# A change to a kernel

A Trainium2 kernel in raw Bass for eight cores. Each change is traced through the code before it is run; then its result is given, and at the end why.

## The inputs

From the reference program:

~~~python
kernel_name = 'mk_adaln_d1_jaxref_r4_1ace7e'
~~~

The reference program's inputs, by name, type and shape, before any split over the cores:

~~~text
L0_attn_hidden_states: float32 [4, 512, 1024]
L0_attn_in_proj_w: float32 [1024, 4096]
L0_attn_conv_w: float32 [2048, 4]
L0_attn_conv_b: float32 [2048]
L0_attn_x_proj_w: float32 [96, 2048]
L0_attn_dt_proj_w: float32 [2048, 64]
L0_attn_dt_bias: float32 [2048]
L0_attn_A_log: float32 [2048, 16]
L0_attn_D_param: float32 [2048]
L0_attn_out_proj_w: float32 [1024, 2048]
L0_attn_dt_ln_w: float32 [64]
L0_attn_B_ln_w: float32 [16]
L0_attn_C_ln_w: float32 [16]
L0_ffn_W_res: float32 [16, 1024]
L0_ffn_W_pre: float32 [4, 1024]
L0_ffn_W_post: float32 [4, 1024]
L0_ffn_H_res_base: float32 [4, 4]
L0_ffn_H_pre_base: float32 [4]
L0_ffn_H_post_base: float32 [4]
L0_ffn_gate: float32 [1]
L0_ffn_W_branch: float32 [256, 256]
L0_c: float32 [4, 1024]
L0_wmod: float32 [1024, 6144]
~~~

## The kernel

This version passes the check below. Parts that the changes do not touch are left out, as marked.

~~~python
from contextlib import ExitStack
import concourse.bass as bass
from concourse import mybir
F32, F32R = mybir.dt.float32, mybir.dt.float32r
ALU = mybir.AluOpType
ACT = mybir.ActivationFunctionType
AX = mybir.AxisListType.X
CORES = 8
P = 128
B, L, H = 4, 512, 1024
DIN, N, K, R = 2048, 16, 4, 64
TM = B * L // CORES
T = 2 * TM
M0 = T - TM
TT, MT = T // P, TM // P
KH, KD = H // P, DIN // P
E = R + 2 * N
S, C = 4, 256
NL = S * S + 2 * S
# ... lines 20 to 39 stand in the diff
OUT_STEP = 2
PASSES = ((0, 0), (0, 1), (1, 0))
ON_PE = 3
BALANCE_ASK = 7
class Steps:
    def __init__(self, eng, sem):
        self.eng, self.sem, self.n = eng, sem, 0
    def mark(self, ins):
        ins.then_inc(self.sem, 1)
        self.n += 1
# ... lines 50 to 78 stand in the diff
        with ExitStack() as first:
            def part(name, shape):
                return first.enter_context(nc.sbuf_tensor(name, shape, F32R))
            hT_parts = [part(f"hT_part{i}", [P, KH, T]) for i in range(2)]
            pairs = [part(f"w_parts{i}", [P, 2, H]) for i in range(HEAD - 1)]
            part("x_proj_place", [P, KD // 2, TM])
# ... lines 85 to 95 stand in the diff
        tmp = sb("tmp", [P, 6, T])
# ... lines 97 to 105 stand in the diff
        dtb = sb("dtb", [P, KD])
        alog = sb("alog", [P, KD, N])
        dsc = sb("dsc", [P, KD])
        dpw = sb("dpw", [R, DIN])
# ... lines 110 to 116 stand in the diff
        wlg = sb("wlg", [P, KH, NL])
# ... lines 118 to 135 stand in the diff
        modw = [dt_sb[:, 4 * r:4 * r + 4].rearrange("p (i a) t -> p i (a t)", i=2) for r in range(4)]
        c_bc, c_th, junk = (tmp[:, 2 * i:2 * i + 2].rearrange("p a t -> p (a t)") for i in range(3))
        signs = [tmp[:, 2 * i:2 * i + 2].rearrange("p a t -> p (a t)") for i in range(2)]
        cacc, cth = [tmp[:, i] for i in range(2)], [tmp[:, 2 + i] for i in range(2)]
        e_, e1_, l_ = ([tmp[:, 2 * k + i] for i in range(2)] for k in range(3))
# ... lines 141 to 150 stand in the diff
            return wring[:, i % WR]
# ... lines 152 to 156 left out
        h2 = dt_sb[:, 4:8].rearrange("p (q a) t -> p q (a t)", q=MT)
# ... lines 158 to 168 stand in the diff
        Pb, Eb = (xc_sb[:, 9, 64 + 16 * i:64 + 16 * i + MT * 2 * S] for i in range(2))
# ... lines 170 to 174 left out
        def slot_in(prefix, ring, i):
            return s[f"{prefix}{i % ring}"], 16 * (i // ring + 1)
        @block.sync
        def _(sp):
# ... lines 179 to 183 left out
            def load_mod_cols(k):
                if k >= 4:
                    sp.wait_ge(s["modc_done"], k - 3)
                sp.dma_start(modw[k % 4], w_mod_cols[k]).then_inc(s[f"modw_in{k % 4}"], 16)
            def used(i):
                if i < W_Z:
                    return s["w_split"], i - W_X + 1
# ... lines 191 to 198 stand in the diff
                    sp.wait_ge(*used(i - WR))
                if i < W_MOD:
                    src = w_in[i].rearrange("p k c -> p (k c)")
                elif i < W_OUT:
                    src = w_mod[(i - W_MOD) // QUARTERS, (i - W_MOD) % QUARTERS]
                else:
                    src = w_out[i - W_OUT]
                sem, _ = slot_in("w_in", WR, i)
# ... lines 207 to 215 stand in the diff
            load_mod_cols(1)
# ... lines 217 to 229 left out
            for dst, src in later:
# ... lines 231 to 238 stand in the diff
            loaded = W_Z + WR
# ... lines 240 to 250 stand in the diff
            sp.dma_start(out[0], x1[:, 0]).then_inc(s["out_st"], 16)
            sp.wait_ge(s["out_ready"], ON_PE)
            sp.dma_start(out[1], x1[:, 1]).then_inc(s["out_st"], 16)
            sp.wait_ge(s["out_st"], 16 * MT)
        @block.tensor
        def _(pe):
# ... lines 257 to 290 left out
            for kt in range(HEAD, KD):
# ... lines 292 to 295 left out
                else:
                    ssm(2 * (kt - HEAD))
# ... lines 298 to 327 stand in the diff
                    pe.wait_ge(s["sum_done"], MT * (N * (g + 1) - 1) + tt + 1)
# ... lines 329 to 364 stand in the diff
                        mm = pe.matmul(ps[2 * tt + half][:], z_sb[:, kt, tt * P:(tt + 1) * P],
                                       wslot(W_OUT + kt)[:, half * 512:(half + 1) * 512], start=(kt == 0), stop=(kt == KD - 1))
                        if kt == KD - 1:
                            mm.then_inc(s["out_mm"], 1)
                if MT - 1 in tiles and kt < KD - 1:
# ... lines 370 to 384 stand in the diff
            for tt in range(MT):
                for kt in range(KD - GK, KD):
                    project_out(kt, [tt])
            for tt in range(MT):
                pe.wait_ge(s["h2_done"], tt + 1)
                for j in range(2):
                    bank = 4 + j
# ... lines 392 to 423 left out
        def _(act):
            own = Steps(act, s["act_own"])
# ... lines 426 to 462 left out
            act.activation(ssq[0:E, :], ps[6][0:E, :], ACT.Square).then_inc(s["ssq_done"], 1)
            act.wait_ge(s["ms_done"], 1)
            own.link(act.activation(ssq[0:E, :], ps[7][0:E, :], ACT.Ln))
            act.activation(ssq[0:E, :], ssq[0:E, :], ACT.Exp, scale=-0.5).then_inc(s["rstd_rms"], 1)
# ... lines 467 to 522 stand in the diff
                own.link(act.activation(sm[:, 1, tt:tt + 1], sm[:, 0, tt:tt + 1], ACT.Ln))
                act.activation(sm[:, 1, tt:tt + 1], sm[:, 1, tt:tt + 1], ACT.Exp, scale=-0.5).then_inc(s["rstd2_ready"], 1)
# ... lines 525 to 527 left out
                act.activation(sq_out, h2[:, tt], ACT.Square, accum_out=Lall[:, tt, NL:NL + 1]).then_inc(s["ssq2_done"], 1)
# ... lines 529 to 565 left out
        def _(pool):
            def split_w(kt):
                pool.wait_ge(s["w_high"], kt + 1)
                pool.tensor_tensor(w_parts(kt)[:, 1], wslot(W_X + kt), w_parts(kt)[:, 0].bitcast(F32), ALU.subtract).then_inc(s["w_split"], 1)
# ... lines 570 to 573 left out
                pool.tensor_tensor(hT_parts[1][:, k, :], hT[:, k, :], hT_parts[0][:, k, :].bitcast(F32), ALU.subtract).then_inc(s["hT_split"], 1)
# ... lines 575 to 578 left out
                    split_w(HEAD)
# ... lines 580 to 596 stand in the diff
            for tt in range(MT):
# ... lines 598 to 602 left out
                pool.tensor_tensor(yp[:, tt], yp[:, tt], rows[:, 3], ALU.mult).then_inc(s["pool_own"], 1)
# ... lines 604 to 606 left out
        def _(dve):
            own = Steps(dve, s["dve_own"])
            def ts(out_, in_, a, b_, op0, op1=None):
                return dve.tensor_scalar(out_, in_, a, b_, op0, op1) if op1 is not None else dve.tensor_scalar(out_, in_, a, None, op0)
            def newton(r, v, t):
                own.link(dve.tensor_tensor(t, r, r, ALU.mult))
                own.link(dve.tensor_tensor(t, t, v, ALU.mult))
# ... lines 614 to 619 stand in the diff
            dve.scalar_tensor_tensor(ccol[:, 1], ccol[:, 1], 1.0, ccol[:, 0], ALU.add, ALU.mult).then_inc(s["silu_c"], 1)
            for tt in range(TT):
                dve.wait_ge(s[f"x_in{tt}"], 16)
                for half in range(2):
                    ins = dve.bn_stats(st[:, tt, half, :], x4[:, tt, 512 * half:512 * half + 512])
# ... lines 625 to 650 left out
                dve.tensor_copy(w_parts(kt)[:, 0], wslot(W_X + kt)).then_inc(s["w_high"], 1)
# ... lines 652 to 655 left out
                dve.tensor_copy(hT_parts[0][:, k, :], hT[:, k, :]).then_inc(s["hT_high"], 1)
# ... lines 657 to 666 left out
            dve.wait_ge(s["conv_in"], 16 * 4)
# ... lines 668 to 674 stand in the diff
            own.link(ts(gcol[:, 3:4], gcol[:, 2:3], -1.0, 1.0, ALU.mult, ALU.add))
# ... lines 676 to 695 left out
            def softplus(kt, part):
                i = kt % 2
                if part == 0:
                    dve.wait_ge(s["l_ready"], kt + 1)
                    own.mark(dve.scalar_tensor_tensor(e1_[i], e1_[i], 1.0, e_[i], ALU.subtract, ALU.subtract))
                elif part == 1:
                    dve.wait_ge(s["dve_own"], own.n)
                    own.mark(dve.tensor_tensor(l_[i], l_[i], e1_[i], ALU.subtract))
# ... lines 704 to 730 stand in the diff
                    ins = dve.scalar_tensor_tensor(ysum(g, tt), ps[4 + tt][:], c, ysum(g, tt), ALU.mult, ALU.add)
                ins.then_inc(s["sum_done"], 1)
            def silu_z(g):
                dve.wait_ge(s["tanh_z"], g + 1)
                dve.scalar_tensor_tensor(zgroup(g), zth[:], 1.0, zgroup(g), ALU.add, ALU.mult).then_inc(s["z_silu"], 1)
# ... lines 736 to 747 left out
            def floor_row(r, sign, part, done):
# ... lines 749 to 753 left out
                dve.wait_ge(s["dve_own"], own.n)
                if part == 1:
                    own.mark(dve.scalar_tensor_tensor(g, g, -1.0, g, ALU.mult, ALU.max))
                elif part == 2:
# ... lines 758 to 778 stand in the diff
                if step:
# ... lines 780 to 783 left out
                scan(GK * step + 3)
# ... lines 785 to 797 stand in the diff
                    floor_row(0, signs[0], n - FLOOR_STEP, "ga_ready")
# ... lines 799 to 913 left out
def kernel(**inputs):
# ... lines 915 to 918 left out
    att = {k[len("L0_attn_"):]: v for k, v in a.items() if k.startswith("L0_attn_")}
# ... lines 920 to 925 stand in the diff
    averages[E] = EPS_RMS
    w_mod = a["L0_wmod"]
    shared = {
# ... lines 929 to 932 left out
        "x_proj": cols(att["x_proj_w"].T, KD),
# ... lines 934 to 939 stand in the diff
        "averages": averages,
# ... lines 941 to 949 left out
    halves = L // TM
    maps = []
    for core in range(CORES):
        b, half = divmod(core, halves)
# ... lines 954 to 960 stand in the diff
        own = {k: np.ascontiguousarray(v) for k, v in own.items()}
# ... lines 962 to 965 left out
    build(nc, out=out, **args)
    r = run(nc, maps, core_ids=list(range(CORES)))
    return np.concatenate([r.results[core]["out_y"].reshape(TM, H) for core in range(CORES)]).reshape(B, L, H)
~~~

## The check

Each version is built for the chip and then run in the instruction-level simulator with its race detector on. The run must end, and the outputs must be finite and agree with the reference within bounds. A version can fail by a data race, a semaphore race, a deadlock, NaN or inf, wrong values, a read of memory that it has not written, or a refusal by the build. The simulator fills memory that was never written with NaN and refuses most reads of bytes that still belong to an earlier tile.

## Change 1, to the kernel above

~~~diff
--- before.py
+++ after.py
@@ -20,20 +20,24 @@
 ITERS, REFRESH, TAU = 50, 16, 0.1
 EPS_LN, EPS_RMS, EPS_FFN = 1e-5, 1e-6, 1.1920929e-07
 G_MIN = 0.25
-A_LEAST = 1e-24
-RESET = 1e28
+OFF_DIAGONAL = -1e4
 GK = 4
 NG = KD // GK
 STEPS = NG * N
-HR, VR, UR, BR, WR = 6, 4, 8, 4, 5
+QN = 4
+QUADS = NG * N // QN
+UNITS = 4 * QUADS
+KR = P // 2
+HR, VR, UR, BR, WR, ER, AR = 8, 2, 8, 4, 5, 2, 2
 HEAD = 4
 EXTRA = 2
 OTHER_MOD = 8
 QUARTERS = 4
 W_X, W_Z, W_MOD, W_OUT = 0, KD, 2 * KD, 2 * KD + OTHER_MOD * QUARTERS
 W_ALL = W_OUT + KD
-DT_GAP = 3
-DT_LAG = 2
+Z_FIRST = 4
+EARLY_UNITS = 6
+MOD_STEP = 31
 GATE_STEP = 1
 TANH_STEP, SILU_STEP = 12, 15
 FLOOR_STEP = 4
@@ -50,29 +54,54 @@
     def link(self, ins):
         self.mark(ins)
         self.eng.wait_ge(self.sem, self.n)
-def z_units(step):
-    g, n = divmod(step, N)
-    first = 4 if g == 0 else GATE_STEP + 1
-    return [g * KD // 2 + n - first] if g < 2 and first <= n < first + KD // 2 else []
-def mod_units(step):
-    g, n = divmod(step, N)
-    after_z = GATE_STEP + 1 + KD // 2
-    early = N - after_z
-    if g == 1 and n >= after_z:
-        return [n - after_z]
-    i = early + 2 * (n - GATE_STEP - 1)
-    return [i, i + 1] if g == 2 and early <= i < OTHER_MOD * QUARTERS else []
-def dt_units(step):
-    g, n = divmod(step, N)
-    return [GK * (g + 1) + n // DT_GAP] if g + 1 < NG and n % DT_GAP == 0 and n < DT_GAP * GK else []
+def units_by(step):
+    if step < -1:
+        return QN
+    return EARLY_UNITS if step < 0 else min(UNITS, 8 + 56 * step // 47)
+def prefix_units(step):
+    return range(units_by(step - 1), units_by(step))
+def unit_place(k):
+    quad, i = divmod(k, 4)
+    g, q = divmod(quad, N // QN)
+    pair, tt = divmod(i, 2)
+    return quad, g, q, pair, tt
+def full_quads(step):
+    return [k // 4 for k in prefix_units(step) if k % 4 == 3]
+def z_halves(step):
+    halves = []
+    for kt in range(Z_FIRST, KD):
+        first = 1 + 12 * (kt - Z_FIRST) // 5
+        if first <= step <= first + 1:
+            halves.append((kt, step - first))
+    return halves
+def dt_step(kt):
+    c = kt - GK
+    return 2 * c if c < GK else 3 * c - 3
+def dt_units(step, lag=0):
+    return [kt for kt in range(GK, KD) if dt_step(kt) + lag == step]
+def u_units(step):
+    units = []
+    for kt in range(GK, KD):
+        g = kt // GK
+        free = N * (g - 1) + 1 + kt % GK if g >= 2 else 0
+        if max(dt_step(kt) + 3, free) == step:
+            units.append(kt)
+    return units
+def part_units(step):
+    m, odd = divmod(step - MOD_STEP, 2)
+    return [m] if 0 <= m < OTHER_MOD and not odd else []
+def sum_units(step):
+    return part_units(step - 1)
 def out_units(step):
     g, n = divmod(step, N)
     return [n - OUT_STEP] if g == NG - 1 and OUT_STEP <= n < OUT_STEP + KD - GK else []
 def loads_used(step):
-    return W_Z + sum(len(z_units(i)) + len(mod_units(i)) + len(out_units(i)) for i in range(step))
-def build(nc, x, ident, carry, c_row, c_cols, w_in, conv_w, conv_b, x_proj, dt_proj, dt_bias, A_log, D_param,
+    z = sum(half for i in range(step) for _, half in z_halves(i))
+    mod = sum(len(part_units(i)) for i in range(step))
+    return W_Z + Z_FIRST + z + mod * QUARTERS + sum(len(out_units(i)) for i in range(step))
+def build(nc, x, ident, carry, c_row, c_cols, w_in, conv_w, conv_b, x_proj, dt_proj, dt_bias, A_log, A_diag, D_param,
           w_out, ln_w, averages, w_mod_cols, w_mod, W_logits, bases, gate, W_branch, out):
-    b_rows = nc.dram_tensor("b_rows", (N, T), F32).ap()
+    b_rows = nc.dram_tensor("b_rows", (N, TM), F32).ap()
     with ExitStack() as ctx:
         def sb(name, shape):
             return ctx.enter_context(nc.sbuf_tensor(name, shape, F32))
@@ -85,11 +114,13 @@
             pairs.append(part(f"w_parts{HEAD - 1}", [P, 2, H]))
             part("xc_place", [P, HEAD, T])
             pairs += [part(f"w_parts{HEAD + i}", [P, 2, H]) for i in range(EXTRA)]
-        u_sb = sb("u_sb", [P, UR, T])
-        vy = sb("vy", [P, VR + 2 * MT, T])
-        hring = sb("hring", [P, HR, T])
+        u_sb = sb("u_sb", [P, UR, TM])
+        hring = sb("hring", [P, HR, TM])
+        vy = sb("vy", [P, 2 * VR + 2 * MT, T])
         zth = sb("zth", [P, GK, TM])
-        bbc = sb("bbc", [P, BR, T])
+        bbc = sb("bbc", [P, BR, TM])
+        a_diag = sb("a_diag", [P, AR, GK * QN * KR])
+        ering = sb("ering", [P, ER, 2 * QN * P])
         z_sb = sb("z_sb", [P, KD, TM])
         xc_sb = sb("xc_sb", [P, KD, T])
         dt_sb = sb("dt_sb", [P, KD, T])
@@ -97,9 +128,14 @@
         wring = sb("wring", [P, WR, H])
         hT = sb("hT", [P, KH, T])
         idn = sb("idn", [P, P])
-        flags = sb("flags", [P, 2])
+        flags = sb("flags", [P, 1])
+        corner = sb("corner", [P, P])
+        ones = sb("ones", [P, 1])
+        u_pre = sb("u_pre", [P, 2, TM])
+        h0_rows = sb("h0_rows", [P, T])
+        h0 = sb("h0", [P, QUADS, QN, GK])
         ccol = sb("ccol", [P, 2, KH])
-        ccb = sb("ccb", [P, KH, P])
+        ccb = sb("ccb", [P, KH, 32])
         modc = sb("modc", [P, 2, KH])
         cw = sb("cw", [P, KD, K])
         cb = sb("cb", [P, KD])
@@ -110,7 +146,7 @@
         lnw = sb("lnw", [E, 1])
         avg = sb("avg", [E + 1, E])
         nrm = sb("nrm", [E + 1, T])
-        ccm = sb("ccm", [P, MT, 2 * N])
+        ccm = sb("ccm", [P, TT, 2 * N])
         st = sb("st", [P, TT, 2, 6])
         mv = sb("mv", [P, TT, 2])
         sm = sb("sm", [P, 3, TT])
@@ -118,18 +154,21 @@
         base = sb("base", [P, NL])
         gcol = sb("gcol", [P, 4])
         wbr = sb("wbr", [P, C // P, C])
-        ps = [ctx.enter_context(nc.psum_tensor(f"bank{i}", [P, T], F32)) for i in range(6)]
+        x_pair = ctx.enter_context(nc.psum_tensor("x_pair", [P, 2, T], F32))
+        ps = [x_pair[:, i] for i in range(2)]
+        ps += [ctx.enter_context(nc.psum_tensor(f"bank{i}", [P, T], F32)) for i in range(2, 6)]
         pair = ctx.enter_context(nc.psum_tensor("bank_pair", [P, 2, T], F32))
         ps += [pair[:, i] for i in range(2)]
         c_ps = pair[:].rearrange("p a t -> p (a t)")
         names = """early_in conv_in later_in x_in0 x_in1 x_in2 x_in3 modw_in0 modw_in1 modw_in2 modw_in3 w_in0 w_in1 w_in2
-            w_in3 w_in4 mod_part out_used tanh_c silu_c rates gate_exp var_ready rstd_ready xn_done xn_turned hT_done modc_done
+            w_in3 w_in4 out_used tanh_c silu_c rates gate_exp var_ready rstd_ready xn_done xn_turned hT_done modc_done
             tail_cut x_proj_done tap_done conv_done tanh_done xc_done ssm_done ssq_done ms_done rstd_rms nrm_done
-            b_st c_turned c_done dt_mm l_ready dt_done u_done dt_ready b_in0 b_in1 b_in2 b_in3 da_ready v_ready
+            b_st c_turned c_done dt_mm l_ready dt_done u_done b_in0 b_in1 b_in2 b_in3 da_ready v_ready
             scan_done h_turned sum_done z_mm z_ev mod_mm mod_ev conv_w_ready tanh_z z_silu y_turned gate_read gate_done out_mm
             xres_in ga_ready gb_ready var2_ready rstd2_ready h2_done ssq2_done h2_turned h2_ev logit_mm logit_ev ask answer
             pre_diag pre_turned pre_ev branch_mm y_scaled x1_done mix_diag mix_mm out_ready out_st ccb_done
-            act_own pool_own dve_own w_high w_split hT_high hT_split""".split()
+            act_own pool_own dve_own a_in0 a_in1 a_ready s_done upre_done u_turned ut_ready dt_read x_mm parts_ready sum_mm
+            e_ready w_ready c_mm c_ev h0_mm h0_ready corner_done w_high w_split hT_high hT_split""".split()
         s = {n: ctx.enter_context(nc.semaphore(n)) for n in names}
         x4 = vy[:].rearrange("p (q a) t -> p q (a t)", q=TT)
         xn = xc_sb[:, KD // 2:KD].rearrange("p (q a) t -> p q (a t)", q=TT)
@@ -141,10 +180,18 @@
         rows = hT[:].rearrange("p (r a) t -> p r (a t)", r=4)
         xpw = z_sb[:, 0:KD * E // TM].rearrange("p a t -> p (a t)").rearrange("p (k e) -> p k e", e=E)
         ssq = tmp[0:E + 1, 4]
-        def vslot(i):
-            return vy[:, i % VR]
+        def vslot(step):
+            return vy[:, 2 * (step % VR):2 * (step % VR) + 2].rearrange("p a (b t) -> p (a b) t", t=TM)
         def ysum(g, tt):
-            return vy[:, VR + (g % 2) * MT + tt]
+            return vy[:, 2 * VR + (g % 2) * MT + tt]
+        def suffix(kt):
+            return xc_sb[:, kt, 0:M0]
+        def u_turned(kt):
+            return dt_sb[:, kt, 0:M0]
+        def rates_of(quad):
+            return a_diag[:, quad % AR].rearrange("p (j n c) -> p j n c", j=GK, n=QN)
+        def weighted(k):
+            return ering[:, k % ER].rearrange("p (j n d) -> p j n d", j=2, n=QN)
         def zgroup(g):
             return z_sb[:, GK * g:GK * g + GK]
         def wslot(i):
@@ -158,11 +205,12 @@
         h2T = dt_sb[:, 8:12].rearrange("p a (b t) -> p (a b) t", t=TM)
         prod = dt_sb[:, 12:14]
         preT = dt_sb[:, 12].rearrange("p (q c) -> p q c", q=MT)
-        sq_out = hring[:, 0:2].rearrange("p a t -> p (a t)")
-        yp = hring[:, 2:6].rearrange("p (q a) t -> p q (a t)", q=MT)
+        sq_out = hring[:, 0:4].rearrange("p a t -> p (a t)")
+        yp = ering
+        mod_parts = tmp[:, 0]
         gated = [t.rearrange("p (i a) t -> p i (a t)", i=S) for t in (vy[:, 0:8], xc_sb[:, 0:8])]
         diag = tmp[:].rearrange("p a (b c) -> p (a b) c", c=P)
-        xres = u_sb[:, 0:4].rearrange("p (q a) t -> p q (a t)", q=MT)
+        xres = a_diag
         Tb = xc_sb[:, 8, 0:MT * S * S]
         Kb, Zb = (ps[6 + i][:, 0:MT * S * S] for i in range(2))
         Ub, Vb, Mb, Sb_, ub, vb, lnu, lnv = (xc_sb[:, 9, 8 * i:8 * i + MT * S] for i in range(8))
@@ -191,8 +239,7 @@
                 if i < W_MOD:
                     return s["z_mm"], i - W_Z + 1
                 if i < W_OUT:
-                    m, q = divmod(i - W_MOD, QUARTERS)
-                    return (s["mod_mm"], m + 1) if q == QUARTERS - 1 else (s["mod_part"], m * (QUARTERS - 1) + q + 1)
+                    return s["mod_mm"], (i - W_MOD) // QUARTERS + 1
                 return s["out_used"], i - W_OUT + 1
             def load_w(i):
                 if i >= WR:
@@ -207,9 +254,14 @@
                 sp.dma_start(wslot(i), src).then_inc(sem, 16)
             def load_b(step):
                 if step >= BR:
-                    sp.wait_ge(s["v_ready"], GK * (step - BR + 1))
+                    sp.wait_ge(s["v_ready"], step - BR + 1)
                 sem, _ = slot_in("b_in", BR, step)
                 sp.dma_start(bbc[:, step % BR], b_rows[step % N].partition_broadcast(P)).then_inc(sem, 16)
+            def load_rates(quad):
+                if quad >= AR:
+                    sp.wait_ge(s["e_ready"], 4 * (quad - AR + 1))
+                sem, _ = slot_in("a_in", AR, quad)
+                sp.dma_start(a_diag[:, quad % AR], A_diag[quad]).then_inc(sem, 16)
             load_mod_cols(0)
             load_w(0)
             load_w(1)
@@ -231,8 +283,11 @@
                 sp.dma_start(dst, src).then_inc(s["later_in"], 16)
             for i in range(HEAD + 1, W_Z + WR):
                 load_w(i)
+            sp.wait_ge(s["x_proj_done"], KD)
+            for quad in range(AR):
+                load_rates(quad)
             sp.wait_ge(s["nrm_done"], 1)
-            sp.dma_start(b_rows, nrm[R:R + N, :]).then_inc(s["b_st"], 16)
+            sp.dma_start(b_rows, nrm[R:R + N, M0:T]).then_inc(s["b_st"], 16)
             sp.wait_ge(s["b_st"], 16)
             for step in range(BR):
                 load_b(step)
@@ -240,11 +295,15 @@
             for step in range(STEPS):
                 if step and step + BR - 1 < STEPS:
                     load_b(step + BR - 1)
+                for quad in full_quads(step - 4):
+                    if quad + AR < QUADS:
+                        load_rates(quad + AR)
                 while loaded < min(W_ALL, loads_used(step) + WR):
                     load_w(loaded)
                     loaded += 1
-                if step == (NG - 1) * N + 1:
-                    sp.dma_start(xres, x[TT - MT:TT].rearrange("q p h -> p q h")).then_inc(s["xres_in"], 16)
+                if step == (NG - 1) * N + 4:
+                    sp.wait_ge(s["e_ready"], UNITS)
+                    sp.dma_start(xres[:], x[TT - MT:TT].rearrange("q p h -> p q h")).then_inc(s["xres_in"], 16)
             for i in range(loaded, W_ALL):
                 load_w(i)
             sp.wait_ge(s["out_ready"], 1)
@@ -298,30 +357,111 @@
                     ssm(2 * (kt - HEAD) + 1)
             for kt in range(KD - 2, KD):
                 ssm(kt)
+            DT_BANK = [0, 1, 4, 5]
+            in_pair = []
+            in_mid = []
+            def pair_free():
+                if in_pair:
+                    pe.wait_ge(*in_pair.pop())
+            def mid_free():
+                if in_mid:
+                    pe.wait_ge(*in_mid.pop())
+            def early_z(kt):
+                pe.wait_ge(*slot_in("w_in", WR, W_Z + kt))
+                if kt >= 2:
+                    pe.wait_ge(s["z_ev"], kt - 1)
+                for k in range(KH):
+                    mm = pe.matmul(ps[2 + kt % 2][:, 0:TM], wslot(W_Z + kt)[:, k * P:(k + 1) * P], hT[:, k, M0:T],
+                                   start=(k == 0), stop=(k == KH - 1))
+                mm.then_inc(s["z_mm"], 1)
+            def dt_product(kt):
+                if kt >= GK:
+                    pair_free()
+                bank = DT_BANK[kt] if kt < GK else 0
+                pe.matmul(ps[bank][:], dpw[:, kt * P:(kt + 1) * P], nrm[0:R, :], start=True, stop=True).then_inc(s["dt_mm"], 1)
+                if kt >= GK:
+                    in_pair.append((s["dt_read"], kt + 1))
+            def turn_u(kt, dst):
+                pe.wait_ge(s["upre_done"], kt + 1)
+                for tt in range(MT):
+                    mm = pe.transpose(dst[:, tt * P:(tt + 1) * P], u_pre[:, kt % 2, tt * P:(tt + 1) * P], idn[:])
+                mm.then_inc(s["u_turned"], 1)
+            def exponents(k):
+                quad, g, q, half, tt = unit_place(k)
+                if k % 4 == 0:
+                    pe.wait_ge(s["a_ready"], quad + 1)
+                pe.wait_ge(s["s_done"], GK * g + 2 * half + 2)
+                pair_free()
+                for j in range(2):
+                    kt = GK * g + 2 * half + j
+                    for r in range(2):
+                        rows_ = slice(r * KR, (r + 1) * KR)
+                        mm = pe.matmul(ps[r][:, j * TM:(j + 1) * TM], suffix(kt)[rows_, tt * P:(tt + 1) * P],
+                                       rates_of(quad)[rows_, 2 * half + j], start=True, stop=True)
+                mm.then_inc(s["x_mm"], 1)
+                in_pair.append((s["e_ready"], k + 1))
+            def contract(k):
+                quad, g, q, half, tt = unit_place(k)
+                pe.wait_ge(s["w_ready"], k + 1)
+                if k % 4 == 0 and quad:
+                    pe.wait_ge(s["c_ev"], quad)
+                for j in range(2):
+                    lo = 32 * (2 * half + j)
+                    mm = pe.matmul(ps[2][lo:lo + 32, :], ccm[:, tt, :], weighted(k)[:, j], start=(tt == 0), stop=(tt == 1))
+                mm.then_inc(s["c_mm"], 1)
+            def pick_h0(quad):
+                q = quad % (N // QN)
+                pe.wait_ge(s["c_ev"], quad + 1)
+                mid_free()
+                for i in range(QN):
+                    n = QN * q + i
+                    mm = pe.matmul(ps[3][:, TM + i * GK:TM + (i + 1) * GK], h0_rows[:, i * P:(i + 1) * P], idn[:, n::32],
+                                   start=True, stop=True)
+                mm.then_inc(s["h0_mm"], 1)
+                in_mid.append((s["h0_ready"], quad + 1))
+            early_z(0)
             pe.wait_ge(s["ssq_done"], 1)
             pe.matmul(ps[7][0:E, :], avg[:], ssq, start=True, stop=True).then_inc(s["ms_done"], 1)
+            early_z(1)
             pe.wait_ge(s["nrm_done"], 1)
-            def dt_product(kt):
-                if kt >= 2:
-                    pe.wait_ge(s["dt_done"], kt - 1)
-                pe.matmul(ps[kt % 2][:], dpw[:, kt * P:(kt + 1) * P], nrm[0:R, :], start=True, stop=True).then_inc(s["dt_mm"], 1)
-            dt_product(0)
-            for tt in range(MT):
-                mm = pe.transpose(ps[3][:, tt * 2 * N:(tt + 1) * 2 * N], nrm[R:E, M0 + tt * P:M0 + (tt + 1) * P], idn[R:E, R:E])
+            for kt in range(GK):
+                dt_product(kt)
+            for tt in range(TT):
+                mm = pe.transpose(ps[7][:, tt * 2 * N:(tt + 1) * 2 * N], nrm[R:E, tt * P:(tt + 1) * P], idn[R:E, R:E])
             mm.then_inc(s["c_turned"], 1)
-            for kt in range(1, GK):
-                dt_product(kt)
+            early_z(2)
+            for kt in range(2):
+                turn_u(kt, ps[6][:, kt * TM:(kt + 1) * TM])
+            pe.wait_ge(s["dt_read"], 2)
+            exponents(0)
+            early_z(3)
+            exponents(1)
+            pe.wait_ge(s["c_done"], 2)
+            for kt in range(2, GK):
+                turn_u(kt, ps[7][:, (kt - 2) * TM:(kt - 1) * TM])
+            exponents(2)
+            pe.wait_ge(s["z_ev"], Z_FIRST)
+            contract(0)
+            exponents(3)
+            contract(1)
+            exponents(4)
+            contract(2)
+            exponents(5)
+            contract(3)
+            pick_h0(0)
             def turn_h(step):
                 pe.wait_ge(s["scan_done"], GK * (step + 1))
                 for tt in range(MT):
                     if step:
                         pe.wait_ge(s["sum_done"], MT * (step - 1) + tt + 1)
                     g, n = divmod(step, N)
+                    if step == 0:
+                        pe.wait_ge(s["dt_read"], GK)
                     if n == 0 and g:
                         pe.wait_ge(s["gate_read"], GK * (MT * (g - 1) + tt + 1))
                     for j in range(GK):
                         mm = pe.transpose(ps[4 + tt][:, j * P:(j + 1) * P],
-                                          hring[:, (GK * step + j) % HR, M0 + tt * P:M0 + (tt + 1) * P], idn[:])
+                                          hring[:, (GK * step + j) % HR, tt * P:(tt + 1) * P], idn[:])
                     mm.then_inc(s["h_turned"], 1)
             def turn_y(g):
                 for tt in range(MT):
@@ -329,36 +469,41 @@
                     for j in range(GK):
                         mm = pe.transpose(ps[4 + tt][:, j * P:(j + 1) * P], ysum(g, tt)[:, j * P:(j + 1) * P], idn[:])
                     mm.then_inc(s["y_turned"], 1)
-            def project_z(kt):
-                pe.wait_ge(*slot_in("w_in", WR, W_Z + kt))
-                if kt >= 2:
-                    pe.wait_ge(s["z_ev"], kt - 1)
-                elif kt == 1:
-                    pe.wait_ge(s["c_done"], 1)
-                for k in range(KH):
-                    mm = pe.matmul(ps[2 + kt % 2][:, 0:TM], wslot(W_Z + kt)[:, k * P:(k + 1) * P], hT[:, k, M0:T],
+            def project_z(kt, half):
+                if half == 0:
+                    pe.wait_ge(*slot_in("w_in", WR, W_Z + kt))
+                mid_free()
+                for k in range(half * KH // 2, (half + 1) * KH // 2):
+                    mm = pe.matmul(ps[3][:, 0:TM], wslot(W_Z + kt)[:, k * P:(k + 1) * P], hT[:, k, M0:T],
                                    start=(k == 0), stop=(k == KH - 1))
-                mm.then_inc(s["z_mm"], 1)
-            def mod_rows(i):
-                m, q = divmod(i, QUARTERS)
-                if q == 0:
-                    if m == 0:
-                        pe.wait_ge(s["ccb_done"], 1)
-                    if m < 2:
-                        pe.wait_ge(s["z_ev"], KD)
-                    else:
-                        pe.wait_ge(s["mod_ev"], m - 1)
-                pe.wait_ge(*slot_in("w_in", WR, W_MOD + i))
+                if half == 1:
+                    mm.then_inc(s["z_mm"], 1)
+                    in_mid.append((s["z_ev"], kt + 1))
+            def mod_part(m):
+                if m == 0:
+                    pe.wait_ge(s["ccb_done"], 1)
+                for i in range(QUARTERS):
+                    pe.wait_ge(*slot_in("w_in", WR, W_MOD + QUARTERS * m + i))
+                pair_free()
                 for a in range(KH // QUARTERS):
-                    k = q * (KH // QUARTERS) + a
-                    mm = pe.matmul(ps[2 + m % 2][:], ccb[:, k, :], wslot(W_MOD + i)[:, a * 512:(a + 1) * 512], start=(k == 0), stop=(k == KH - 1))
-                mm.then_inc(s["mod_mm" if q == QUARTERS - 1 else "mod_part"], 1)
+                    for i in range(QUARTERS):
+                        k = i * (KH // QUARTERS) + a
+                        mm = pe.matmul(ps[0][32 * i:32 * i + 32, :], ccb[:, k, :], wslot(W_MOD + QUARTERS * m + i)[:, a * 512:(a + 1) * 512],
+                                       start=(a == 0), stop=(a == KH // QUARTERS - 1))
+                mm.then_inc(s["mod_mm"], 1)
+                in_pair.append((s["parts_ready"], m + 1))
+            def mod_sum(m):
+                if m == 0:
+                    pe.wait_ge(s["corner_done"], 4)
+                pair_free()
+                pe.matmul(ps[0][:], corner[:], mod_parts, start=True, stop=True).then_inc(s["sum_mm"], 1)
+                in_pair.append((s["mod_ev"], m + 1))
             def project_out(kt, tiles):
                 pe.wait_ge(*slot_in("w_in", WR, W_OUT + kt))
                 if kt == 0:
-                    pe.wait_ge(s["dt_done"], KD)
-                    pe.wait_ge(s["z_ev"], KD)
-                    pe.wait_ge(s["mod_ev"], OTHER_MOD)
+                    pe.wait_ge(s["h0_ready"], QUADS)
+                    pair_free()
+                    mid_free()
                 for tt in tiles:
                     pe.wait_ge(s["gate_done"], MT * (kt // GK) + tt + 1)
                     for half in range(2):
@@ -370,15 +515,31 @@
                     mm.then_inc(s["out_used"], 1)
             for step in range(STEPS):
                 g, n = divmod(step, N)
-                for kt in dt_units(step):
-                    dt_product(kt)
                 if g and n == 0:
                     turn_y(g - 1)
                 turn_h(step)
-                for kt in z_units(step):
-                    project_z(kt)
-                for i in mod_units(step):
-                    mod_rows(i)
+                units = prefix_units(step)
+                for k in units[:1]:
+                    exponents(k)
+                for k in prefix_units(step - 1):
+                    contract(k)
+                for quad in full_quads(step - 2):
+                    if quad:
+                        pick_h0(quad)
+                for kt, half in z_halves(step):
+                    project_z(kt, half)
+                for kt in dt_units(step):
+                    dt_product(kt)
+                for kt in dt_units(step, 3):
+                    pair_free()
+                    turn_u(kt, ps[0])
+                    in_pair.append((s["ut_ready"], kt + 1))
+                for m in part_units(step):
+                    mod_part(m)
+                for m in sum_units(step):
+                    mod_sum(m)
+                for k in units[1:]:
+                    exponents(k)
                 for kt in out_units(step):
                     project_out(kt, range(MT))
             turn_y(NG - 1)
@@ -467,56 +628,129 @@
             def log_part(kt):
                 i = kt % 2
                 act.wait_ge(s["dt_mm"], kt + 1)
+                src = ps[(0, 1, 4, 5)[kt] if kt < GK else 0]
                 if kt >= 2:
                     act.wait_ge(s["dt_done"], kt - 1)
-                own.link(act.activation(e_[i], ps[i][:], ACT.Abs, bias=dtb[:, kt:kt + 1]))
+                own.mark(act.activation(e_[i], src[:], ACT.Abs, bias=dtb[:, kt:kt + 1]))
+                act.activation(dt_sb[:, kt], src[:], ACT.Relu, bias=dtb[:, kt:kt + 1]).then_inc(s["dt_read"], 1)
+                act.wait_ge(s["act_own"], own.n)
                 own.link(act.activation(e_[i], e_[i], ACT.Exp, scale=-1.0))
                 own.link(act.activation(e1_[i], e_[i], ACT.Identity, bias=1.0))
-                act.activation(dt_sb[:, kt], ps[i][:], ACT.Relu, bias=dtb[:, kt:kt + 1])
                 act.activation(l_[i], e1_[i], ACT.Ln).then_inc(s["l_ready"], 1)
             def copy_z(kt):
                 act.wait_ge(s["z_mm"], kt + 1)
-                act.activation(z_sb[:, kt], ps[2 + kt % 2][:, 0:TM], ACT.Copy).then_inc(s["z_ev"], 1)
-            def copy_mod(m):
+                bank = 2 + kt % 2 if kt < Z_FIRST else 3
+                act.activation(z_sb[:, kt], ps[bank][:, 0:TM], ACT.Copy).then_inc(s["z_ev"], 1)
+            def exp_rates(quad):
+                act.wait_ge(*slot_in("a_in", AR, quad))
+                act.activation(a_diag[:, quad % AR], a_diag[:, quad % AR], ACT.Exp).then_inc(s["a_ready"], 1)
+            def copy_turned(kt, src):
+                act.wait_ge(s["u_turned"], kt + 1)
+                act.activation(u_turned(kt), src, ACT.Copy).then_inc(s["ut_ready"], 1)
+            def exponentials(k):
+                act.wait_ge(s["x_mm"], k + 1)
+                if k >= ER:
+                    act.wait_ge(s["c_mm"], k - ER + 1)
+                act.activation(ering[:, k % ER].rearrange("p (c r j) -> p r c j", r=2, j=KR),
+                               x_pair[:].rearrange("p r (c j) -> p r c j", j=KR), ACT.Exp, scale=-1.0).then_inc(s["e_ready"], 1)
+            def take_rows(quad):
+                act.wait_ge(s["c_mm"], 4 * quad + 4)
+                if quad:
+                    act.wait_ge(s["h0_mm"], quad)
+                act.activation(h0_rows[:], ps[2][:], ACT.Copy).then_inc(s["c_ev"], 1)
+            def take_h0(quad):
+                act.wait_ge(s["h0_mm"], quad + 1)
+                act.activation(h0[:, quad], ps[3][:, TM:TM + QN * GK].rearrange("p (n j) -> p n j", n=QN), ACT.Copy).then_inc(s["h0_ready"], 1)
+            def take_parts(m):
                 act.wait_ge(s["mod_mm"], m + 1)
                 if m == 0:
+                    act.wait_ge(s["dt_done"], KD - 1)
+                act.activation(mod_parts, ps[0][:], ACT.Copy).then_inc(s["parts_ready"], 1)
+            def copy_mod(m):
+                act.wait_ge(s["sum_mm"], m + 1)
+                if m == 0:
                     act.wait_ge(s["z_mm"], KD)
-                act.activation(rows[:, m // 2, (m % 2) * 512:(m % 2 + 1) * 512], ps[2 + m % 2][:], ACT.Identity,
+                act.activation(rows[:, m // 2, (m % 2) * 512:(m % 2 + 1) * 512], ps[0][:], ACT.Identity,
                                bias=1.0 if m // 2 == 2 else 0.0, scale=0.5).then_inc(s["mod_ev"], 1)
-            def decay(step, j):
+            def decay(step, half):
                 g, n = divmod(step, N)
-                i, kt = GK * step + j, GK * g + j
-                if n == 0:
-                    act.wait_ge(s["dt_ready"], kt + 1)
-                if i >= 2:
-                    act.wait_ge(s["scan_done"], i - 1)
-                act.activation(ps[6 + i % 2][:], dt_sb[:, kt, :], ACT.Exp, scale=alog[:, kt, n:n + 1]).then_inc(s["da_ready"], 1)
+                if step:
+                    act.wait_ge(s["scan_done"], GK * (step - 1) + 2 * half + 2)
+                for j in range(2):
+                    kt = GK * g + 2 * half + j
+                    if n == 0:
+                        act.wait_ge(s["dt_done"], kt + 1)
+                    ins = act.activation(ps[6 + half][:, j * TM:(j + 1) * TM], dt_sb[:, kt, M0:T], ACT.Exp, scale=alog[:, kt, n:n + 1])
+                ins.then_inc(s["da_ready"], 1)
             def tanh_of_z(g):
                 act.preload_act_table_set("exp_and_others")
                 if g:
                     act.wait_ge(s["gate_done"], MT * g)
                 act.activation(zth[:], zgroup(g), ACT.Tanh, scale=0.5).then_inc(s["tanh_z"], 1)
+                if g < 2:
+                    act.preload_act_table_set("natural_log_exp_and_others")
+            for quad in range(AR):
+                exp_rates(quad)
+            copy_z(0)
             log_part(0)
+            copy_z(1)
             act.wait_ge(s["c_turned"], 1)
-            act.activation(ccm[:], ps[3][:, 0:MT * 2 * N].rearrange("p (q c) -> p q c", q=MT), ACT.Copy).then_inc(s["c_done"], 1)
+            act.activation(ccm[:, 0:MT], ps[7][:, 0:MT * 2 * N].rearrange("p (q c) -> p q c", q=MT), ACT.Copy, scale=flags[:, 0:1]
+                           ).then_inc(s["c_done"], 1)
+            act.activation(ccm[:, MT:TT], ps[7][:, MT * 2 * N:TT * 2 * N].rearrange("p (q c) -> p q c", q=MT), ACT.Copy
+                           ).then_inc(s["c_done"], 1)
             log_part(1)
-            for step in range(STEPS):
+            log_part(2)
+            copy_z(2)
+            for kt in range(2):
+                copy_turned(kt, ps[6][:, kt * TM:(kt + 1) * TM])
+            exponentials(0)
+            log_part(3)
+            copy_z(3)
+            exponentials(1)
+            for kt in range(2, GK):
+                copy_turned(kt, ps[7][:, (kt - 2) * TM:(kt - 1) * TM])
+            exponentials(2)
+            exponentials(3)
+            decay(0, 0)
+            decay(0, 1)
+            exponentials(4)
+            take_rows(0)
+            take_h0(0)
+            exponentials(5)
+            for step in range(1, STEPS + 2):
                 g, n = divmod(step, N)
-                for j in range(GK):
-                    decay(step, j)
-                    if step == 0 and j + 2 < GK:
-                        log_part(j + 2)
-                    if n == TANH_STEP and j == 0:
+                if step < STEPS:
+                    decay(step, 0)
+                units = prefix_units(step - 2) if step > 1 else ()
+                for k in units[:1]:
+                    exponentials(k)
+                if step < STEPS:
+                    decay(step, 1)
+                    if n == TANH_STEP:
                         tanh_of_z(g)
-                for kt in dt_units(step - 1):
-                    if kt % GK == 0 and g:
-                        act.preload_act_table_set("natural_log_exp_and_others")
+                for kt in dt_units(step - 2):
                     log_part(kt)
-                for kt in z_units(step - 2):
-                    copy_z(kt)
-                for i in mod_units(step - 2):
-                    if i % QUARTERS == QUARTERS - 1:
-                        copy_mod(i // QUARTERS)
+                for kt in dt_units(step - 2, 3):
+                    copy_turned(kt, ps[0][:, 0:M0])
+                for m in part_units(step - 2):
+                    take_parts(m)
+                for m in sum_units(step - 2):
+                    copy_mod(m)
+                for k in units[1:]:
+                    exponentials(k)
+                for quad in full_quads(step - 3):
+                    if quad:
+                        take_rows(quad)
+                for quad in full_quads(step - 4):
+                    if quad:
+                        take_h0(quad)
+                for kt, half in z_halves(step - 2):
+                    if half:
+                        copy_z(kt)
+                for k in prefix_units(step - 1):
+                    if k % 4 == 0 and k // 4 >= AR:
+                        exp_rates(k // 4)
             act.preload_act_table_set("natural_log_exp_and_others")
             for tt in range(MT):
                 act.wait_ge(s["var2_ready"], tt + 1)
@@ -580,17 +814,32 @@
             for kt in range(HEAD + 1, KD):
                 split_w(kt)
             pool.wait_ge(s["silu_c"], 2)
-            pool.tensor_copy(ccb[:], ccol[:, 1].rearrange("p (k o) -> p k o", o=1).to_broadcast([P, KH, P])).then_inc(s["ccb_done"], 1)
-            for step in range(STEPS):
+            pool.tensor_copy(ccb[:], ccol[:, 1].rearrange("p (k o) -> p k o", o=1).to_broadcast([P, KH, 32])).then_inc(s["ccb_done"], 1)
+            def weigh(k):
+                quad, g, q, half, tt = unit_place(k)
+                lo = GK * g + 2 * half
+                pool.wait_ge(s["e_ready"], k + 1)
+                u = dt_sb[:, lo:lo + 2, tt * P:(tt + 1) * P].rearrange("p j (o d) -> p j o d", o=1).to_broadcast([P, 2, QN, P])
+                pool.tensor_tensor(weighted(k), weighted(k), u, ALU.mult).then_inc(s["w_ready"], 1)
+            def make_v(step):
                 g, n = divmod(step, N)
                 pool.wait_ge(*slot_in("b_in", BR, step))
-                for j in range(GK):
-                    i, kt = GK * step + j, GK * g + j
-                    if n == 0:
-                        pool.wait_ge(s["u_done"], kt + 1)
-                    if i >= VR:
-                        pool.wait_ge(s["scan_done"], i - VR + 1)
-                    pool.tensor_tensor(vslot(i), u_sb[:, kt % UR], bbc[:, step % BR], ALU.mult).then_inc(s["v_ready"], 1)
+                if n == 0:
+                    pool.wait_ge(s["u_done"], GK * (g + 1))
+                if step >= VR:
+                    pool.wait_ge(s["scan_done"], GK * (step - VR + 1))
+                lo = GK * g % UR
+                b = bbc[:, step % BR].rearrange("p (o t) -> p o t", o=1).to_broadcast([P, GK, TM])
+                pool.tensor_tensor(vslot(step), u_sb[:, lo:lo + GK], b, ALU.mult).then_inc(s["v_ready"], 1)
+            weigh(0)
+            weigh(1)
+            make_v(0)
+            weigh(2)
+            weigh(3)
+            for step in range(1, STEPS):
+                make_v(step)
+                for k in prefix_units(step - 2):
+                    weigh(k)
             pool.wait_ge(s["gb_ready"], 1)
             pool.wait_ge(s["h2_done"], MT)
             pool.wait_ge(s["ask"], BALANCE_ASK)
@@ -614,6 +863,11 @@
                 own.link(ts(t, t, -0.5, 1.5, ALU.mult, ALU.add))
                 own.link(dve.tensor_tensor(r, r, t, ALU.mult))
             dve.memset(nrm[E:E + 1, :], 1.0)
+            own.mark(dve.memset(ones[:], 1.0))
+            own.mark(dve.memset(corner[:], 0.0))
+            dve.wait_ge(s["dve_own"], own.n)
+            for i in range(4):
+                dve.memset(corner[32 * i:32 * i + 1, :], 1.0).then_inc(s["corner_done"], 1)
             dve.wait_ge(s["early_in"], 16 * 4)
             dve.wait_ge(s["tanh_c"], 2)
             dve.scalar_tensor_tensor(c_ps, c_th, 1.0, c_bc, ALU.add, ALU.mult).then_inc(s["silu_c"], 1)
@@ -668,7 +922,7 @@
             ts(cw[:], cw[:], 0.5, None, ALU.mult).then_inc(s["conv_w_ready"], 1)
             ts(cb[:], cb[:], 0.5, None, ALU.mult).then_inc(s["conv_w_ready"], 1)
             dve.wait_ge(s["rates"], 1)
-            own.mark(ts(alog[:], alog[:], A_LEAST, -1.0, ALU.max, ALU.mult))
+            own.mark(ts(alog[:], alog[:], -1.0, None, ALU.mult))
             dve.wait_ge(s["gate_exp"], 1)
             own.link(ts(gcol[:, 1:2], gcol[:, 1:2], 1.0, None, ALU.add))
             own.link(dve.reciprocal(gcol[:, 2:3], gcol[:, 1:2]))
@@ -704,27 +958,40 @@
                 else:
                     dve.wait_ge(s["dve_own"], own.n)
                     dve.tensor_tensor(dt_sb[:, kt], dt_sb[:, kt], l_[i], ALU.add).then_inc(s["dt_done"], 1)
+            def suffix_sums(kt):
+                dve.wait_ge(s["dt_done"], kt + 1)
+                if kt >= 2:
+                    dve.wait_ge(s["u_turned"], kt - 1)
+                dve.tensor_tensor(u_pre[:, kt % 2], dt_sb[:, kt, 0:M0], xc_sb[:, kt, 0:M0], ALU.mult).then_inc(s["upre_done"], 1)
+                dve.wait_ge(s["upre_done"], kt + 1)
+                own.mark(dve.memset(xc_sb[:, kt, M0 - 1:M0], 0.0))
+                dve.tensor_tensor_scan(xc_sb[:, kt, M0 - 2::-1], ones[:, 0:1].to_broadcast([P, M0 - 1]), dt_sb[:, kt, M0 - 1:0:-1], 0.0, ALU.mult, ALU.add
+                                       ).then_inc(s["s_done"], 1)
             def make_u(kt):
                 dve.wait_ge(s["dt_done"], kt + 1)
                 if kt >= UR:
-                    dve.wait_ge(s["v_ready"], GK * N * (kt // GK - 1))
-                dve.tensor_tensor(u_sb[:, kt % UR], dt_sb[:, kt], xc_sb[:, kt], ALU.mult).then_inc(s["u_done"], 1)
-            def reset_state(kt):
-                dve.wait_ge(s["u_done"], kt + 1)
-                ts(dt_sb[:, kt, M0:M0 + 1], dt_sb[:, kt, M0:M0 + 1], flags[:, 1:2], None, ALU.add).then_inc(s["dt_ready"], 1)
+                    dve.wait_ge(s["v_ready"], N * (kt // GK - 1))
+                dve.tensor_tensor(u_sb[:, kt % UR], dt_sb[:, kt, M0:T], xc_sb[:, kt, M0:T], ALU.mult).then_inc(s["u_done"], 1)
             def scan(i):
-                step = i // GK
-                dve.wait_ge(s["v_ready"], i + 1)
-                dve.wait_ge(s["da_ready"], i + 1)
+                step, j = divmod(i, GK)
+                g, n = divmod(step, N)
+                if j == 0:
+                    dve.wait_ge(s["v_ready"], step + 1)
+                    if n % QN == 0:
+                        dve.wait_ge(s["h0_ready"], step // QN + 1)
+                if j % 2 == 0:
+                    dve.wait_ge(s["da_ready"], i // 2 + 1)
                 if i >= HR:
                     dve.wait_ge(s["h_turned"], MT * ((i - HR) // GK + 1))
-                dve.tensor_tensor_scan(hring[:, i % HR], ps[6 + i % 2][:], vslot(i), 0.0, ALU.mult, ALU.add).then_inc(s["scan_done"], 1)
+                bank, half = 6 + j // 2, j % 2
+                dve.tensor_tensor_scan(hring[:, i % HR], ps[bank][:, half * TM:(half + 1) * TM], vslot(step)[:, j], h0[:, step // QN, n % QN, j:j + 1],
+                                       ALU.mult, ALU.add).then_inc(s["scan_done"], 1)
             def add_state(step, tt):
                 g, n = divmod(step, N)
                 dve.wait_ge(s["h_turned"], MT * step + tt + 1)
                 if step == 0:
-                    dve.wait_ge(s["c_done"], 1)
-                c = ccm[:, tt, N + n:N + n + 1]
+                    dve.wait_ge(s["c_done"], 2)
+                c = ccm[:, MT + tt, N + n:N + n + 1]
                 if n == 0:
                     ins = ts(ysum(g, tt), ps[4 + tt][:], c, None, ALU.mult)
                 else:
@@ -758,21 +1025,15 @@
                     own.mark(ts(g, g, G_MIN, None, ALU.max))
                 else:
                     dve.scalar_tensor_tensor(g, sign, -1.0, g, ALU.add, ALU.mult).then_inc(s[done], 1)
-            def time_step(kt):
+            for kt in range(GK):
                 for part in range(3):
                     softplus(kt, part)
+                suffix_sums(kt)
                 make_u(kt)
-                reset_state(kt)
-            time_step(0)
-            time_step(1)
             for step in range(STEPS):
                 g, n = divmod(step, N)
                 scan(GK * step)
-                if step == 0:
-                    time_step(2)
                 scan(GK * step + 1)
-                if step == 0:
-                    time_step(3)
                 if g and n == GATE_STEP:
                     for tt in range(MT):
                         skip(g - 1, tt)
@@ -785,13 +1046,14 @@
                 if g and n == GATE_STEP + 1:
                     for tt in range(MT):
                         gate_sums(g - 1, tt)
-                for j in range(GK if g + 1 < NG else 0):
-                    kt, part = GK * (g + 1) + j, n - DT_GAP * j - DT_LAG
-                    if 0 <= part < 3:
-                        softplus(kt, part)
-                    if part == 3:
-                        make_u(kt)
-                        reset_state(kt)
+                for kt in dt_units(step, 2):
+                    softplus(kt, 0)
+                    softplus(kt, 1)
+                for kt in dt_units(step, 3):
+                    softplus(kt, 2)
+                    suffix_sums(kt)
+                for kt in u_units(step):
+                    make_u(kt)
                 if n == SILU_STEP:
                     silu_z(g)
                 if g == NG - 1 and FLOOR_STEP <= n < FLOOR_STEP + 4:
@@ -920,6 +1182,11 @@
     ffn = {k[len("L0_ffn_"):]: v for k, v in a.items() if k.startswith("L0_ffn_")}
     def cols(w, k):
         return w.reshape(k, P, *w.shape[1:]).swapaxes(0, 1)
+    def diagonal(w):
+        d = np.full((NG, N // QN, 2, KR, GK, QN, KR), OFF_DIAGONAL, np.float32)
+        for c in range(KR):
+            d[:, :, :, c, :, :, c] = w.reshape(NG, GK, 2, KR, N // QN, QN)[:, :, :, c].transpose(0, 3, 2, 1, 4)
+        return d.reshape(QUADS, P, GK * QN * KR)
     averages = np.zeros((E + 1, E), np.float32)
     for lo, hi in ((0, R), (R, R + N), (R + N, E)):
         averages[lo:hi, lo:hi] = 1.0 / (hi - lo)
@@ -934,6 +1201,7 @@
         "dt_proj": att["dt_proj_w"].T,
         "dt_bias": cols(att["dt_bias"], KD),
         "A_log": cols(att["A_log"], KD),
+        "A_diag": diagonal(att["A_log"]),
         "D_param": cols(att["D_param"], KD),
         "w_out": att["out_proj_w"].T.reshape(KD, P, H),
         "ln_w": np.concatenate([att["dt_ln_w"], att["B_ln_w"], att["C_ln_w"]]).reshape(E, 1),
@@ -954,7 +1222,7 @@
         tokens = att["hidden_states"][b].reshape(halves, TM, H)
         own = {
             "x": np.concatenate([tokens[0], tokens[half]]).reshape(TT, P, H),
-            "carry": np.tile(np.array([[1.0, 0.0] if half else [0.0, RESET]], np.float32), (P, 1)),
+            "carry": np.full((P, 1), 1.0 if half else 0.0, np.float32),
             "c_row": a["L0_c"][b],
             "c_cols": a["L0_c"][b].reshape(KH, P).T,
         }
~~~

### Trace

1. Hunks in order.
- Constants: `QN=4`, `QUADS=16`, `UNITS=64`, `KR=64`, rings `HR=8, VR=2, ER=2, AR=2`. `A_LEAST` and `RESET` go.
- Schedules: `units_by`, `z_halves`, `dt_units`, `u_units`, `part_units` replace the old ones.
- SBUF: `u_sb`, `hring` and `bbc` shrink to `TM=256`. `a_diag`, `ering`, `corner`, `ones`, `u_pre`, `h0_rows` and `h0` are new.
- PSUM: banks 0 and 1 become `x_pair`.
- Views: `suffix` is `xc_sb[:, kt, 0:256]`; `u_turned` is `dt_sb[:, kt, 0:256]`; `yp` moves to `ering`, `xres` to `a_diag`.
- SP: `load_rates`, a half-size `b_rows`, and a one-semaphore mod ring.
- PE: `exponents`, `contract`, `pick_h0`, `turn_u`, split z, quadrant mod rows.
- ACT: `exponentials`, `copy_turned`, `take_rows`, `take_h0`, decay in halves.
- Pool: `weigh` and one `make_v` per step.
- DVE: `suffix_sums`, scans with an initial state, a new softplus schedule.
- Host: `diagonal`, `A_diag`, one-column `carry`.

2. The diagonal and the exponents. `diagonal` yields `[16, 128, 4*4*64]`, which is `a_diag[:, slot]` of 1024 columns. `exponents` uses 64 contraction rows at partitions 0 or 64, with 128 output rows and 256 columns at `j*TM` in bank r. Each matmul is complete with `start=True, stop=True`, so a cleared bit in the shared bank loses no partial sum. Shapes agree.

3. Decay and scan banks. `decay(step, half)` waits `scan_done >= 4*(step-1)+2*half+2`. For step 1 half 0 that is 2, the two scans out of bank 6; for half 1 it is 4. Scan `i` waits `da_ready >= i//2+1`. For step 63 half 1 the wait is 4*62+4 = 252, the last scan of step 62. `take_h0` and `h0_ready` precede the first scan of each quad. Banks 6 and 7 also held `turn_u` output, but ACT copies that before `decay(0, 0)`, and PE writes it only before the scans. This closes.

4. `v` ring. `make_v(step)` waits `scan_done >= 4*(step-1)` for `VR=2`, so step 2 waits for 4, the scans of step 0 in the same slot. Scans wait `v_ready >= step+1`. This closes.

5. `suffix_sums(kt)`, which reads `dt_sb`. The DVE order is `dve.tensor_tensor(u_pre[:, kt % 2], dt_sb[:, kt, 0:M0], ...)` with `upre_done`, then `dve.wait_ge(s["upre_done"], kt + 1)`, a memset of column 255, and `dve.tensor_tensor_scan(xc_sb[:, kt, M0 - 2::-1], ..., dt_sb[:, kt, M0 - 1:0:-1], ...)` with `s_done`. The scan covers output columns 254 to 0 and reads `dt_sb` columns 255 to 1, 255 each. The write to `xc_sb` is safe against the earlier product's read because of the `upre_done` wait.

6. Question: who else touches `dt_sb[:, kt, 0:256]` while that scan reads? `copy_turned(kt)` on ACT: `act.wait_ge(s["u_turned"], kt + 1)` then `act.activation(u_turned(kt), src, ACT.Copy)`, and `u_turned(kt)` is exactly `dt_sb[:, kt, 0:M0]`. Its producer, `turn_u`, waits only `pe.wait_ge(s["upre_done"], kt + 1)`. The path from DVE is therefore `upre_done`, transpose, `u_turned`, copy. It leaves DVE before the scan is issued; the scan announces itself only on `s_done`.

7. Search for another edge, with kt = 0. ACT runs, before `copy_turned(0, ...)`: `exp_rates`, `copy_z(0)`, `log_part(0)`, `copy_z(1)`, the two `ccm` copies, `log_part(1)`, `log_part(2)`, `copy_z(2)`. The only DVE-fed wait there is `dt_done >= 1` in `log_part(2)`, and that increment comes before `suffix_sums(0)`. PE before `turn_u(0)` waits for `dt_mm` inputs, `z_ev` and `upre_done >= 1`. `exponents(0)`, with `s_done >= 2`, comes after both `turn_u(0)` and `turn_u(1)` on PE, and `exponentials(0)` comes after `copy_turned(1)` on ACT. Nothing orders scan 0 before the copy.

8. Could kt = 1 give the order in passing? `upre_done >= 2` is signalled by a product queued after scan 0, but `copy_turned(0)` waits for `u_turned >= 1` only, met by `turn_u(0)`. The Trainium skill describes the engines as independent processors synchronized only through semaphores, so a DVE read and an ACT write need one. For kt = 1 not even that later product helps; kt = 2 and 3 follow only `exponentials(1)`, which implies `s_done >= 2`, short of 3 and 4.

9. A middle trip, kt = 4: `dt_step(4)=0`. `suffix_sums(4)` runs at DVE step 3; PE `turn_u(4, ps[0])` is at step 3, and ACT `copy_turned` is in iteration 5. ACT's intervening waits on `scan_done` could give an order there through later DVE work, but the early kt have no such work between. The unordered pair at kt = 0 to 3 stands: an ACT write to columns 0..255 against a DVE read of columns 1..255.

10. Bank 3. Z half 0 leaves an open accumulation in columns 0..255; `pick_h0` uses `start=True` into columns 256 onwards of the same 2 KiB bank. `z_halves` gives kt = 4 its halves at steps 1 and 2. Unit 7 falls in step 0, so `full_quads(0)` gives quad 1 and `pick_h0(1)` runs at step 2, before `project_z(4, 1)`. The Trainium skill's PSUM page says a `first_mm` matmul clears the bits of the whole bank over the quadrants written, here all four. Half 1 has `start=False` and so overwrites half 0's sum. `mid_free` orders reads, but does not keep bits. The same happens at steps 6, 9, 16, 23 and 26, so z is wrong.

11. Quadrant groups. `contract` writes lo = 0, 32, 64, 96 in bank 2 with tt 0 then 1 for each; quadrants keep separate bits. `mod_part` also gives each i its own quadrant. These close.

12. Weighing. There are two faults: wrong z values, and the unordered `dt_sb` pair, which the race detector meets during the prefix, before any output exists. The second depends on no timing, since no semaphore path exists on any schedule. The forecast is a data race on `dt_sb[:, kt, 0:M0]` between the suffix scan and `copy_turned`, with the bank 3 loss as the runner-up.

Verdict before the run: it fails with a data race (chance of passing: 4 in 100).

### Result

The version failed with a data race.

~~~text
RaceCondition: Single-core race (core 0)
WRITE(dt_sb) without proper synchronization with prior op READ(dt_sb) which is DVE instruction #160, but this WRITE is only synchronized with DVE instructions through #158.
Prior Instruction I-4848 : DVE TensorScalarPtr out=[dt.float32@xc_sb_set+254:[[8192, 128], [-1, 255]]] in=[dt.float32@ones_set:[[1, 128], [0, 255]], 0, dt.float32@dt_sb_set+255:[[8192, 128], [-1, 255]]] op0=AluOpType.mult reverse0=False op1=AluOpType.add reverse1=False apply_transpose=False is_tensor_scalar_addr=False is_scalar_tensor_tensor=True is_tensor_tensor_scan=True negate_second_output=False  update:S[s_done]++1
Current Instruction I-3113 : ACT Activation wait:S[u_turned]>=1 out=[dt.float32@dt_sb_set:[[8192, 128], [1, 256]]] in=[dt.float32@bank_pair_set:[[1024, 128], [1, 256]], 0, 1, 0] func=ActivationFunctionType.Copy  update:S[ut_ready]++1
~~~

## Trying a fix

Steps 6 and 7 found it: ACT's copy on `u_turned>=1` knows DVE through #158, while scan #160 still reads `dt_sb`. `copy_turned` must also wait for `s_done`, at every kt. The patch also mends step 10's bank loss, quad 2's missing rate load and two wait cycles.

~~~diff
--- before.py
+++ after.py
@@ -57,5 +57,5 @@
 def units_by(step):
     if step < -1:
-        return QN
+        return QN if step == -2 else 0
     return EARLY_UNITS if step < 0 else min(UNITS, 8 + 56 * step // 47)
 def prefix_units(step):
@@ -72,6 +72,8 @@
     for kt in range(Z_FIRST, KD):
         first = 1 + 12 * (kt - Z_FIRST) // 5
-        if first <= step <= first + 1:
-            halves.append((kt, step - first))
+        for half in range(2):
+            at = first + 1 if half or full_quads(first - 1) else first
+            if at == step:
+                halves.append((kt, half))
     return halves
 def dt_step(kt):
@@ -647,4 +649,5 @@
             def copy_turned(kt, src):
                 act.wait_ge(s["u_turned"], kt + 1)
+                act.wait_ge(s["s_done"], kt + 1)
                 act.activation(u_turned(kt), src, ACT.Copy).then_inc(s["ut_ready"], 1)
             def exponentials(k):
@@ -730,4 +733,10 @@
                     if n == TANH_STEP:
                         tanh_of_z(g)
+                for quad in full_quads(step - 3):
+                    if quad:
+                        take_rows(quad)
+                for quad in full_quads(step - 4):
+                    if quad:
+                        take_h0(quad)
                 for kt in dt_units(step - 2):
                     log_part(kt)
@@ -740,10 +749,4 @@
                 for k in units[1:]:
                     exponentials(k)
-                for quad in full_quads(step - 3):
-                    if quad:
-                        take_rows(quad)
-                for quad in full_quads(step - 4):
-                    if quad:
-                        take_h0(quad)
                 for kt, half in z_halves(step - 2):
                     if half:
~~~

`s_done` orders each scan before its copy without a cycle. `load_rates(2)` now runs at SP step 2. Taking rows and h0 before `log_part` frees PE, which waited at step 2 for `h0_ready` and at step 12 for `c_ev` ahead of `dt_product`. Z halves share a step wherever a pick would part them. The risk is another missing order among the many new rings, or a wait in left-out lines; a pass is somewhat likelier than not. Chance of passing: 58 in 100.

The patched version failed with a data race.

~~~text
PsumBankConflict: PSUM bank conflict (core 0): PE WRITE(bank_pair) and the earlier Activation READ(bank_pair) both use PSUM bank 6, partitions 0-31, and nothing orders them: the earlier instruction is Activation instruction #76 and engine PE is only synchronized with Activation instructions through #69. Two engines may not access one 2048-byte PSUM bank within the same 32-partition quadrant at the same time, reads included and whether or not their bytes overlap (here partitions 0-127 on Activation and 0-127 on PE): the bank is one single-ported RAM per partition and the hardware does not arbitrate. On trn2 the NEFF runs to completion and NRT reports TRAINIUM_NC_ERROR_TYPE_PSUM_COLLISION (NRT_EXEC_COMPLETED_WITH_ERR, code 1004), a colliding read can return corrupted data and a colliding Activation or DVE write is mostly dropped; measured for every pairing of a PE write, an Activation read or write and a DVE read or write in one block, clean across quadrants and across banks. Order the two with a semaphore wait, or put them on different banks. (neuron-cc's scheduler fences such pairs, 
~~~

### A second try, on top of the first

The `dt_sb` race is gone; a second fault that it hid now shows. The likely pair in bank 6 is `copy_turned(0)`, the Activation read #76, and `turn_u(1)`, the PE write. `turn_u(0)` raises `u_turned` to 1, so ACT may read columns 0..255 while PE transposes into columns 256..511. PE's `upre_done>=2` proves only `log_part(1)`; seven ACT instructions later, after `log_part(2)` and `copy_z(2)`, comes the copy, matching #69 and #76. The first-trip calls that place two transposes in one bank set it off; kt = 2 and 3 repeat it in bank 7. The message is cut after this. The copies need the bank's last transpose. A wait in `copy_turned` supplies this for both banks without holding PE; later trips have one transpose per copy and `pair_free`.

~~~diff
--- before.py
+++ after.py
@@ -648,5 +648,5 @@
                 act.activation(a_diag[:, quad % AR], a_diag[:, quad % AR], ACT.Exp).then_inc(s["a_ready"], 1)
             def copy_turned(kt, src):
-                act.wait_ge(s["u_turned"], kt + 1)
+                act.wait_ge(s["u_turned"], max(kt + 1, min(GK, kt + 2 - kt % 2)))
                 act.wait_ge(s["s_done"], kt + 1)
                 act.activation(u_turned(kt), src, ACT.Copy).then_inc(s["ut_ready"], 1)
~~~

The waits become 2, 2, 4, 4, then `kt + 1`, so no transpose writes banks 6 or 7 during a copy. No cycle follows: `turn_u(1)` needs only `log_part(1)` and `turn_u(3)` only `log_part(3)`, both ahead of the copies on ACT. The other banks close by such waits as `e_ready`, `c_ev`, `z_ev`, `dt_read` and `h0_ready`. What remains is an order in the steady steps or the left-out tail that no run has reached yet. Chance of passing: 66 in 100.

The patched version passed the check.

The pass confirms that the whole patched version is ordered and agrees in value; it was not run on a chip. The waits cure both hazards. They give up the overlap of the first copy in banks 6 and 7 with the second `turn_u` there; the Z hunk gives up six Z splits. The first try counted two wait cycles, but its ACT reorder removes more: by the printed schedules, `h0_ready` closes a cycle at steps 6, 9 and 16 as it does at step 2. The rate load, Z and ACT order hunks were not tested alone. `s_done` was not needed "at every kt": from kt 4 `decay` waits on later scans. PE could instead wait for `ut_ready` between transposes.

## Why change 1 failed

Engines are ordered only through semaphores, as the Trainium skill's architecture overview states. Before the change ACT only read a finished `dt_sb` slot, after `dt_ready`. On a chip the scan could sum turned u in place of time steps and give wrong exponents; whether the timing would expose it is not run.

The second rule is the skill's PSUM page's: order two engines by bank and quadrant, even where their columns are disjoint.

The trace in hindsight. The forecast was right. Steps 5 to 7 decided it.

The list in step 10 holds on a recount. With z halves starting at 1, 3, 5, 8, 10, 13, 15, 17, 20, 22, 25 and 27, and picks at 2, 6, 9, 13, 16, 19, 23, 26, 29 and on, `pick_h0` falls between two halves at 2, 6, 9, 16, 23 and 26. The bank 3 loss was mended before any run reached it, so no run shows it by itself.

Step 3 closed banks 6 and 7 too soon: it ordered the copies against `decay` and the scans, but not against the second `turn_u` in the same bank. The trace also passed over `load_rates(2)`, which was never called, because `full_quads` never gave quad 0, and the waits of PE and ACT on each other at steps 2, 6, 9, 12 and 16. So step 12's count of two faults was too low.

To carry over. When one engine overwrites a buffer in place after another engine has read it twice, check that some semaphore path orders the write after the last read, not only after the first. When two results share a PSUM bank in the same quadrants, check that no other engine reads the first while the second is being written.
